# A change to a kernel

A Trainium2 kernel in Tile for eight cores. Each change is traced through the code before it is run; then its result is given, and at the end why.

## The inputs

From the reference program:

~~~python
kernel_name = 'mk_prb_d1_jaxref_r8_add70f'
~~~

The reference program's inputs, by name, type and shape, before any split over the cores:

~~~text
L0_attn_hidden_states: bfloat16 [4, 1024, 128]
L0_attn_W_q: bfloat16 [128, 128]
L0_attn_W_k: bfloat16 [128, 128]
L0_attn_W_v: bfloat16 [128, 128]
L0_attn_W_b: bfloat16 [128, 4]
L0_attn_conv_w_q: bfloat16 [128, 4]
L0_attn_conv_w_k: bfloat16 [128, 4]
L0_attn_conv_w_v: bfloat16 [128, 4]
L0_attn_fir_short_w: bfloat16 [4, 32, 3]
L0_attn_fir_long_w: bfloat16 [4, 32, 31]
L0_attn_W_fuse1: bfloat16 [512, 256]
L0_attn_b_fuse1: bfloat16 [256]
L0_attn_W_fuse2: bfloat16 [256, 16]
L0_attn_b_fuse2: bfloat16 [16]
L0_attn_others_log_tau: bfloat16 [4]
L0_attn_norm_w: bfloat16 [32]
L0_attn_W_o: bfloat16 [128, 128]
L0_ffn_Wgate: bfloat16 [128, 8]
L0_ffn_bgate: bfloat16 [8]
L0_ffn_W1: bfloat16 [8, 128, 256]
L0_ffn_b1: bfloat16 [8, 256]
L0_ffn_W2: bfloat16 [8, 128, 256]
L0_ffn_b2: bfloat16 [8, 256]
L0_ffn_Wg: bfloat16 [8, 256, 256]
L0_ffn_bg: bfloat16 [8, 256]
L0_ffn_Wl: bfloat16 [8, 256, 256]
L0_ffn_bl: bfloat16 [8, 256]
L0_ffn_W3: bfloat16 [8, 256, 128]
L0_ffn_b3: bfloat16 [8, 128]
~~~

## The kernel

This version passes the check below.

~~~python
import numpy as np
import ml_dtypes
import concourse.bass as bass
import concourse.tile as tile
from concourse import mybir
from concourse.libnrt import PhysicalAddress
from concourse.replica_groups import get_dma_mask_from_physical, logical_to_physical_core_id
BF = mybir.dt.bfloat16
F32 = mybir.dt.float32
ALU = mybir.AluOpType
AF = mybir.ActivationFunctionType
AX = mybir.AxisListType
POOL = mybir.EngineType.Pool
X = "L0_attn_hidden_states"
LEVELS = (2, 4, 8, 16, 32)
DIAG = 4096.0
HALO = 64
N = 512
def input_shard_spec():
    return {X: (("core_a", "core_b"), "hbm", None)}
def _consts():
    i = np.arange(128)
    r, c = i[:, None], i[None, :]
    blocks = {}
    blocks["ident"] = (r == c) * 1.0
    low = (r == c + 1) & (c % 2 == 0)
    blocks["m2l"] = low * 1.0 + (r == c) / DIAG
    blocks["m2u"] = low.T * 1.0 + (r == c) / DIAG
    blocks["dneg"] = (r == c) * -DIAG
    for b in LEVELS[:4]:
        same = (r // (2 * b)) == (c // (2 * b))
        blocks["mu%d" % b] = (same & ((r // b) % 2 == 0) & ((c // b) % 2 == 1)) * 1.0
    blocks["mA"] = (c >= r) * 1.0
    hb = (r // 32) == (c // 32)
    blocks["bo"] = hb * 1.0
    blocks["bo32"] = hb / 32.0
    blocks["rep"] = (r % 32 == c % 32) * 1.0
    blocks["ones"] = np.ones((128, 128))
    blocks["zero"] = np.zeros((128, 128))
    names = list(blocks)
    arr = np.concatenate([blocks[n] for n in names], axis=1).astype(ml_dtypes.bfloat16)
    return names, np.ascontiguousarray(arr)
def _route(arm, rank):
    me = int(arm) % 128
    base = arm.logical - arm.logical % 8
    phys = logical_to_physical_core_id(base + rank, arm.node_id_4)
    pa = PhysicalAddress.from_phys(phys, node_id=arm.node_id_4)
    return dict(pid=pa.pnc, routing_id=pa.rid, dma_engine_mask=get_dma_mask_from_physical(me, phys))
def kernel(tc, ins, outs):
    nc = tc.nc
    V, S, G, PE, SP = nc.vector, nc.scalar, nc.gpsimd, nc.tensor, nc.sync
    I = {k[3:]: v for k, v in ins.items()}
    x = ins[X]
    out = outs[0]
    names, arr = _consts()
    NCONST = arr.shape[1]
    cdram = nc.inline_tensor(arr, name="kconsts")
    from contextlib import ExitStack
    es = ExitStack()
    with es:
        cp = es.enter_context(tc.tile_pool(name="cp", bufs=1))
        wp = es.enter_context(tc.tile_pool(name="wp", bufs=2))
        psA = es.enter_context(tc.tile_pool(name="psA", bufs=4, space=bass.MemoryType.PSUM))
        psF = es.enter_context(tc.tile_pool(name="psF", bufs=3, space=bass.MemoryType.PSUM))
        psO = es.enter_context(tc.tile_pool(name="psO", bufs=1, space=bass.MemoryType.PSUM))
        dp = es.enter_context(tc.tile_pool(name="dp", bufs=1, space=bass.MemoryType.DRAM))
        def ct(name, shape, dt=BF):
            return cp.tile(shape, dt, name=name)
        def pa(dt=F32):
            return psA.tile([128, 512], dt, name="pa", tag="pa")
        def py_():
            return pa()[:, 0:256]
        def pf(dt=F32):
            return psF.tile([128, 512], dt, name="pf", tag="pf")
        x_h = ct("x_h", [HALO, 128])
        x_snd = ct("x_snd", [HALO, 128])
        recvS = ct("recvS", [128, 128])
        recv = ct("recv", [128, 8, 512])
        out_sb = ct("out_sb", [128, 4, 128])
        x_tm = ct("x_tm", [128, 4, 128])
        SP.dma_start(out=x_tm[:], in_=x[0].rearrange("(p t) d -> p t d", t=4))
        S.dma_start(out=x_snd[:], in_=x[0, 512 - HALO:512, :])
        ltau = ct("ltau", [128, 4])
        S.dma_start(out=ltau[:], in_=I["attn_others_log_tau"][:].partition_broadcast(128))
        wz = ct("wz", [128, 512])
        V.memset(wz[:].bitcast(F32), 0.0)
        G.memset(x_h[:].bitcast(F32), 0.0)
        G.memset(recvS[:].bitcast(F32), 0.0)
        G.memset(recv[:, 0:3].bitcast(F32), 0.0)
        V.memset(recv[:, 3:8].bitcast(F32), 0.0)
        ccm = es.enter_context(tc.collective(replica_groups=[list(range(8))], shared_outs=[x_h[:], recvS[:], recv[:]], sems=4))
        semH, semS, semO0, semO1 = ccm.sems
        S.preload_act_table_set("natural_log_exp_and_others")
        po = psO.tile([128, 512], F32, name="po", tag="po")
        for i in range(10):
            PE.matmul(po[:], lhsT=wz[:, 0:128], rhs=wz[:], start=True, stop=True)
        epsb = ct("epsb", [128, 4], F32)
        for i, v in enumerate((1e-5, 2e-6, 1e-6, 0.0)):
            V.memset(epsb[:, i:i + 1], v)
        def rsqrt(dst, src, ei, tmp):
            n = src.shape[0]
            S.activation(tmp, src, AF.Ln, bias=epsb[0:n, ei:ei + 1])
            return S.activation(dst, tmp, AF.Exp, scale=-0.5)
        cb = ct("cb", [128, NCONST])
        idt = ct("idt", [128, 128])
        SP.dma_start(out=idt[:], in_=cdram[:, 0:128])
        C = {n: cb[:, i * 128:(i + 1) * 128] for i, n in enumerate(names)}
        ident = idt[:]
        C["ident"] = ident
        wqkv = ct("wqkv", [128, 3, 128])
        cw = ct("cw", [128, 3, 512])
        ld = ((0, "attn_W_q", "attn_conv_w_q"), (1, "attn_W_k", "attn_conv_w_k"), (2, "attn_W_v", "attn_conv_w_v"))
        for i, w, c in (ld[1], ld[0], ld[2]):
            SP.dma_start(out=wqkv[:, i, :], in_=I[w][:, :])
            SP.dma_start(out=cw[:, i, :], in_=I[c][:, :].rearrange("c j -> (c j)").partition_broadcast(128))
            if i == 1:
                SP.dma_start(out=cb[:], in_=cdram[:, :])
        wb = ct("wb", [128, 4])
        SP.dma_start(out=wb[:], in_=I["attn_W_b"][:, :])
        wgate = ct("wgate", [128, 8])
        SP.dma_start(out=wgate[:], in_=I["ffn_Wgate"][:, :])
        bgate = ct("bgate", [128, 8])
        SP.dma_start(out=bgate[:], in_=I["ffn_bgate"][:].partition_broadcast(128))
        fsw = ct("fsw", [128, 3])
        flw = ct("flw", [128, 31])
        SP.dma_start(out=fsw[:], in_=I["attn_fir_short_w"][:, :, :].rearrange("h c j -> (h c) j"))
        SP.dma_start(out=flw[:], in_=I["attn_fir_long_w"][:, :, :].rearrange("h c j -> (h c) j"))
        W1 = ct("W1", [128, 8, 256])
        W2 = ct("W2", [128, 8, 256])
        Wg = ct("Wg", [128, 8, 2, 256])
        Wl = ct("Wl", [128, 8, 2, 256])
        W3 = ct("W3", [128, 8, 2, 128])
        b3 = ct("b3", [8, 128])
        wf1 = ct("wf1", [128, 4, 256])
        wf2 = ct("wf2", [128, 2, 16])
        bf2 = ct("bf2", [128, 16])
        nw = ct("nw", [128, 1])
        wo = ct("wo", [128, 128])
        brow = ct("brow", [66, 128])
        def load_ffn(lo, hi):
            SP.dma_start(out=W1[:, lo:hi], in_=I["ffn_W1"][lo:hi].rearrange("e h f -> h e f"))
            SP.dma_start(out=W2[:, lo:hi], in_=I["ffn_W2"][lo:hi].rearrange("e h f -> h e f"))
            for Wt, n in ((Wg, "Wg"), (Wl, "Wl"), (W3, "W3")):
                SP.dma_start(out=Wt[:, lo:hi].rearrange("h e k f -> h (e k) f"), in_=I["ffn_" + n][lo:hi].rearrange("e (k h) f -> h (e k) f", h=128))
        for i, n in enumerate(("b1", "b2", "bg", "bl")):
            SP.dma_start(out=brow[16 * i:16 * i + 16, :], in_=I["ffn_" + n][:, :].rearrange("e (k f) -> (e k) f", f=128))
        SP.dma_start(out=brow[64:66, :], in_=I["attn_b_fuse1"][:].rearrange("(k f) -> k f", f=128))
        load_ffn(0, 2)
        SP.dma_start(out=wf1[:], in_=I["attn_W_fuse1"][:, :].rearrange("(k p) f -> p k f", p=128))
        SP.dma_start(out=wf2[:], in_=I["attn_W_fuse2"][:, :].rearrange("(k p) f -> p k f", p=128))
        SP.dma_start(out=bf2[:], in_=I["attn_b_fuse2"][:].partition_broadcast(128))
        load_ffn(2, 5)
        for h in range(4):
            SP.dma_start(out=nw[32 * h:32 * h + 32, :], in_=I["attn_norm_w"][:].rearrange("(c o) -> c o", o=1))
        SP.dma_start(out=wo[:], in_=I["attn_W_o"][:, :])
        SP.dma_start(out=b3[:], in_=I["ffn_b3"][:, :])
        load_ffn(5, 8)
        for arm in tc.SwitchCoreId([POOL], n=128):
            rank = arm.logical % 8
            if rank % 2 == 0:
                ccm.remote_dma(x_h[:], x_snd[:], remote_sem=semH, **_route(arm, rank + 1))
            else:
                src = logical_to_physical_core_id(arm.logical - 1, arm.node_id_4)
                ne = bin(get_dma_mask_from_physical(src, int(arm) % 128)).count("1")
                ccm.wait_inc(semH, ne, acquire=[x_h[:]])
        hp = tc.high_priority(offset=1000000)
        hp.__enter__()
        st = ct("st", [128, 5, 6], F32)
        mv = ct("mv", [128, 5, 2], F32)
        rstd = ct("rstd", [128, 5], F32)
        for t in range(4):
            V.bn_stats(st[:, t], x_tm[:, t, :])
            V.bn_aggr(mv[:, t], st[:, t])
        lnv = ct("lnv", [128, 5], F32)
        lexp = rsqrt(rstd[:, 0:4], mv[:, 0:4, 1], 0, lnv[:, 0:4])
        xn = ct("xn", [128, 5, 128])
        for t in range(4):
            V.tensor_scalar(xn[:, t], x_tm[:, t, :], mv[:, t, 0:1], rstd[:, t:t + 1], ALU.subtract, ALU.mult)
        wf = ct("wf", [128, 3, 4, 128])
        for i in (1, 0, 2):
            G.tensor_mul(wf[:, i], wqkv[:, i, :].unsqueeze(1).to_broadcast([128, 4, 128]),
                         cw[:, i, :].rearrange("p (c j) -> p j c", j=4))
        xnT = ct("xnT", [128, HALO + N])
        xT = ct("xT", [128, N])
        px = pf(BF)
        for t in range(4):
            PE.transpose(px[:, t * 128:(t + 1) * 128], x_tm[:, t], ident)
        with tc.issue_after(lexp.ins):
            S.copy(xT[:].rearrange("d (p t) -> d t p", t=4), px[:].rearrange("d (t p) -> d t p", t=4))
        pn = pa(BF)
        for t in range(4):
            PE.transpose(pn[:, t * 128:(t + 1) * 128], xn[:, t], ident)
        xd = xnT[:, HALO:].rearrange("d (p t) -> d t p", t=4)
        V.tensor_copy(xd[:, 0:2], pn[:, 0:256].rearrange("d (t p) -> d t p", t=2))
        S.copy(xd[:, 2:4], pn[:, 256:512].rearrange("d (t p) -> d t p", t=2))
        for i in range(1):
            PE.matmul(po[:], lhsT=xn[:, 3], rhs=wz[:], start=True, stop=True)
        hst = V.bn_stats(st[0:HALO, 4], x_h[:])
        V.bn_aggr(mv[0:HALO, 4], st[0:HALO, 4])
        hexp = rsqrt(rstd[0:HALO, 4:5], mv[0:HALO, 4:5, 1], 0, lnv[0:HALO, 4:5])
        itau = ct("itau", [128, 4], F32)
        with tc.issue_after(hexp.ins):
            iexp = S.activation(itau[:], ltau[:], AF.Exp, scale=-1.0)
        with tc.issue_after(iexp.ins):
            spre = S.preload_act_table_set("silu_and_others")
        V.tensor_scalar(xn[0:HALO, 4], x_h[:], mv[0:HALO, 4, 0:1], rstd[0:HALO, 4:5], ALU.subtract, ALU.mult)
        xo = xnT[:, HALO:]
        kT = ct("kT", [128, N])
        qT = ct("qT", [128, N])
        VW = 32 + N + 4
        vT = ct("vT", [128, VW])
        def proj_main(i, mk):
            p = mk()
            for j in (3, 2, 1, 0):
                PE.matmul(p[:, 3 - j:], lhsT=wf[:, i, j], rhs=xnT[:, HALO:HALO - 3 + j + N], start=(j == 3), stop=False, skip_group_check=True)
            return p
        def proj_tail(i, p, dst):
            for j in (2, 1, 0):
                PE.matmul(p[:, 0:3 - j], lhsT=wf[:, i, j], rhs=xnT[:, HALO - 3 + j:HALO], start=False, stop=(j == 0), skip_group_check=True)
            return S.activation(dst, p[:], AF.Silu)
        pk = proj_main(1, pa)
        ph = pa(BF)
        PE.transpose(ph[:, 0:HALO], xn[0:HALO, 4], ident[0:HALO, 0:HALO])
        hcp = V.tensor_copy(xnT[:, 0:HALO], ph[:, 0:HALO])
        pq = proj_main(0, pa)
        proj_tail(1, pk, kT[:])
        proj_tail(0, pq, qT[:])
        PE.matmul(po[:], lhsT=C["zero"], rhs=xo, start=True, stop=False, skip_group_check=True)
        def tok(ap, t):
            return ap.rearrange("c (p t) -> c t p", t=4)[:, t, :]
        with tc.issue_after(hcp.ins):
            ftap = ct("ftap", [128, 34])
            V.tensor_copy(ftap[:, 0:31], flw[:])
            V.tensor_copy(ftap[:, 31:34], fsw[:])
            wcol = ct("wcol", [128, 4, 9])
            V.memset(wcol[:], 0.0)
            p = pa()
            ftm = ct("ftm", [128, 4, 34])
            V.tensor_mul(ftm[:], ftap[:].unsqueeze(1).to_broadcast([128, 4, 34]),
                         C["bo"].rearrange("p (h c) -> p h c", c=32)[:, :, 0:1].to_broadcast([128, 4, 34]))
            PE.matmul(p[:, 0:136], lhsT=C["rep"], rhs=ftm[:].rearrange("p h j -> p (h j)"), start=True, stop=True)
            pw = p[:, 0:136].rearrange("p (h j) -> p h j", h=4)
            for k in range(4):
                ks = slice(32 * k, 32 * k + 32)
                n = 8 if k < 3 else 7
                V.tensor_copy(wcol[ks, :, 0:n], pw[ks, :, k:k + 4 * n - 3:4])
                if k < 3:
                    V.tensor_copy(wcol[ks, :, 8:9], pw[ks, :, 31 + k:32 + k])
            wfir = ct("wfir", [128, 36, 32])
            G.tensor_mul(wfir[:], C["rep"][:, 0:32].unsqueeze(1).to_broadcast([128, 36, 32]),
                         wcol[:].rearrange("p h g -> p (h g)").unsqueeze(2).to_broadcast([128, 36, 32]))
        with tc.issue_after(hcp.ins):
            p = pf()
            for t in range(4):
                PE.matmul(p[:, t * 8:(t + 1) * 8], lhsT=tok(xT[:], t), rhs=wgate[:], start=True, stop=True)
            p2 = pf()
            PE.matmul(p2[:, 0:8], lhsT=C["ones"], rhs=wgate[:], start=True, stop=True)
            csg = ct("csg", [128, 8], F32)
            V.tensor_copy(csg[:], p2[:, 0:8])
            bgf = ct("bgf", [128, 8], F32)
            V.tensor_copy(bgf[:], bgate[:])
            gt = ct("gt", [128, 4, 8], F32)
            V.tensor_mul(gt[:], csg[:].unsqueeze(1).to_broadcast([128, 4, 8]), mv[:, 0:4, 0:1].to_broadcast([128, 4, 8]))
            V.tensor_tensor(gt[:], p[:, 0:32].rearrange("p (t e) -> p t e", t=4), gt[:], ALU.subtract)
        def halves(ap, b, which):
            return ap.rearrange("p t (n two b) -> p t n two b", two=2, b=b)[:, :, :, which, :]
        Uo = ct("Uo", [128, 4, 4, 4, 128])
        Yb = ct("Yb", [128, 5, 4, 4, 128])
        def zero_half(ap, b, which):
            f = ap.rearrange("p h t j -> p (h t) j").bitcast(F32)
            return G.memset(halves(f, b // 2, which), 0.0)
        zer = []
        for li, b in enumerate(LEVELS):
            if li < 4:
                zer.append(zero_half(Uo[:, li], b, 0))
                zer.append(zero_half(Yb[:, li], b, 1))
            else:
                zer.append(G.memset(Yb[:, li].bitcast(F32), 0.0))
        for z in zer:
            tc.add_manual_dep(z.ins, hst.ins.name, mybir.DependencyInfo(mybir.DependencyClass.Sync, mybir.DependencyReason.DATA))
        sqk = ct("sqk", [128, N])
        sqq = ct("sqq", [128, N])
        kp = ct("kp", [128, N])
        qn = ct("qn", [128, N])
        I32 = mybir.dt.int32
        def newton(dst, ms, w, nm):
            ni = ct(nm + "i", [128, w], I32)
            ny = ct(nm + "y", [128, w], I32)
            na = ct(nm + "a", [128, w], F32)
            nb = ct(nm + "b", [128, w], F32)
            V.tensor_single_scalar(ni[:], ms.bitcast(I32), 1, ALU.logical_shift_right)
            V.tensor_scalar(ny[:], ni[:], -1.0, 1597463007.0, ALU.mult, ALU.add)
            yc = ny[:].bitcast(F32)
            for k in range(2):
                V.tensor_mul(na[:], yc, yc)
                V.scalar_tensor_tensor(nb[:], na[:], -0.5, ms, ALU.mult, ALU.mult)
                V.scalar_tensor_tensor(dst if k == 1 else yc, nb[:], 1.5, yc, ALU.add, ALU.mult)
        boc = C["bo"].rearrange("p (h c) -> p h c", c=32)[:, :, 0]
        ms = ct("ms", [128, 48], F32)
        th = ct("thb", [128, 16], F32)
        ib = ct("ib", [128, 16], F32)
        pb = pa()
        for t in range(4):
            PE.matmul(pb[:, 4 * t:4 * t + 4], lhsT=xo[:, 128 * t:128 * t + 128], rhs=wb[:], start=True, stop=True)
        with tc.issue_after(spre.ins):
            S.activation(th[:], pb[:, 0:16], AF.Tanh, scale=0.5)
        V.tensor_scalar(th[:], th[:], 0.5, 0.5, ALU.mult, ALU.add)
        V.tensor_scalar(ms[:, 32:48], th[:], 1e-18, None, ALU.max)
        V.reciprocal(ib[:], ms[:, 32:48])
        V.tensor_mul(sqk[:], kT[:], kT[:])
        V.tensor_mul(sqq[:], qT[:], qT[:])
        V.memset(vT[:, 32 + N:], 0.0)
        pv0 = proj_main(2, pf)
        vsilu = proj_tail(2, pv0, vT[:, 32:32 + N])
        p = pf()
        for j in range(4):
            PE.matmul(p[:, 0:32], lhsT=wf[:, 2, j], rhs=xnT[:, HALO - 35 + j:HALO - 3 + j], start=(j == 0), stop=(j == 3))
        with tc.issue_after(vsilu.ins):
            vsilu = S.activation(vT[:, 0:32], p[:, 0:32], AF.Silu)
        ptk = pa(BF)
        for t in range(4):
            PE.transpose(ptk[:, t * 128:(t + 1) * 128], kT[:, t * 128:(t + 1) * 128], ident)
        pss = pa()
        for t in range(4):
            PE.matmul(pss[:, 4 * t:4 * t + 4], lhsT=sqk[:, 128 * t:128 * t + 128], rhs=boc, start=True, stop=True)
        for t in range(4):
            PE.matmul(pss[:, 16 + 4 * t:16 + 4 * t + 4], lhsT=sqq[:, 128 * t:128 * t + 128], rhs=boc, start=True, stop=True)
        bT = ct("bT", [128, 66], F32)
        p = pf(BF)
        PE.transpose(p[:, 0:66], brow[:], ident[0:66, 0:66])
        V.tensor_copy(bT[:], p[:, 0:66])
        hp.__exit__(None, None, None)
        V4 = ct("V4", [128, 4, VW - 4])
        pe4 = pf()
        for h in range(4):
            hs = slice(32 * h, 32 * h + 32)
            p = pf()
            for k in range(4):
                ks = slice(32 * k, 32 * k + 32)
                PE.matmul(p[ks, :], lhsT=ident[hs, hs], rhs=vT[hs, k:k + 512], start=True, stop=True, tile_position=(32 * h, 32 * k))
            S.copy(V4[:, h, 0:512], p[:])
        for h in range(4):
            for k in range(4):
                ks = slice(32 * k, 32 * k + 32)
                PE.matmul(pe4[ks, 32 * h:32 * h + 32], lhsT=ident[:, 32 * h:32 * h + 32], rhs=vT[:, 512 + k:544 + k], start=True, stop=True, tile_position=(0, 32 * k))
        S.copy(V4[:, :, 512:544], pe4[:, 0:128].rearrange("p (h u) -> p h u", h=4))
        fl = ct("fl", [128, N])
        fs = ct("fs", [128, N])
        for dst, gs in ((fs, (8,)), (fl, tuple(range(8)))):
            p = pf()
            for g in gs:
                u = 30 if g == 8 else 2 + 4 * g
                for h in range(4):
                    PE.matmul(p[32 * h:32 * h + 32, :], lhsT=wfir[:, 9 * h + g], rhs=V4[:, h, u:u + N], start=(g == gs[0]), stop=(g == gs[-1]), tile_position=(0, 32 * h), skip_group_check=True)
            S.copy(dst[:], p[:])
        hp = tc.high_priority(offset=1000000)
        hp.__enter__()
        i2 = names.index("m2l")
        pm = {}
        def dneg(h):
            pm[h] = pa()
            PE.matmul(pm[h][:], lhsT=C["dneg"], rhs=ident.unsqueeze(1).to_broadcast([128, 4, 128]), start=True, stop=False, skip_group_check=True)
        V.scalar_tensor_tensor(ms[:, 0:16], pss[:, 0:16], 1e-6, ib[:], ALU.add, ALU.mult)
        V.tensor_scalar(ms[:, 16:32], pss[:, 16:32], 1e-6, None, ALU.add)
        rr = ct("rr", [128, 48])
        newton(rr[:], ms[:], 48, "n1")
        dneg(0)
        dneg(1)
        Kt = ct("Kt", [128, 4, 128])
        B = ct("B", [128, 4, 4, 64])
        V.tensor_mul(Kt[:].rearrange("p t (h d) -> p t h d", h=4), ptk[:].rearrange("p (t h d) -> p t h d", t=4, h=4)[:, 0:4],
                     rr[:, 0:16].rearrange("p (t h) -> p t h", h=4).unsqueeze(3).to_broadcast([128, 4, 4, 32]))
        p = pa(BF)
        for t in range(4):
            PE.transpose(p[:, t * 128:(t + 1) * 128], Kt[:, t], ident)
        kcp = V.tensor_copy(kp[:, 0:256], p[:, 0:256])
        S.copy(kp[:, 256:512], p[:, 256:512])
        rqx = ct("rqx", [128, 16, 32])
        G.tensor_copy(rqx[:], rr[:, 16:32].unsqueeze(2).to_broadcast([128, 16, 32]))
        G.tensor_copy(B[:, :, :, 32:64], Kt[:].rearrange("p t (h d) -> p t h d", h=4))
        sbt = ct("sbt", [128, 16])
        V.tensor_mul(sbt[:], th[:], rr[:, 32:48])
        with tc.issue_after(kcp.ins):
            V.tensor_mul(gt[:], gt[:], rstd[:, 0:4].unsqueeze(2).to_broadcast([128, 4, 8]))
            V.tensor_add(gt[:], gt[:], bgf[:].unsqueeze(1).to_broadcast([128, 4, 8]))
            m8 = ct("m8", [128, 4, 8], F32)
            for t in range(4):
                V.max(m8[:, t], gt[:, t])
            dd = ct("dd", [128, 4], F32)
            V.tensor_tensor(dd[:], m8[:, :, 0], m8[:, :, 1], ALU.subtract)
            with tc.issue_after(spre.ins):
                S.activation(dd[:], dd[:], AF.Tanh, scale=0.5)
            w2 = ct("w2", [128, 4], F32)
            V.tensor_scalar(w2[:], dd[:], -0.5, 0.5, ALU.mult, ALU.add)
            g1 = ct("g1", [128, 4, 8], F32)
            g2 = ct("g2", [128, 4, 8], F32)
            V.tensor_tensor(g1[:], gt[:], m8[:, :, 0:1].to_broadcast([128, 4, 8]), ALU.is_ge)
            V.tensor_tensor(g2[:], gt[:], m8[:, :, 1:2].to_broadcast([128, 4, 8]), ALU.is_ge)
            V.tensor_mul(g1[:], g1[:], dd[:].unsqueeze(2).to_broadcast([128, 4, 8]))
            V.tensor_mul(g2[:], g2[:], w2[:].unsqueeze(2).to_broadcast([128, 4, 8]))
            comb = ct("comb", [128, 4, 8])
            V.tensor_add(comb[:], g1[:], g2[:])
        TTT = ct("TTT", [128, 4, 1024])
        def Tv(h, w):
            return TTT[:, h, 512 * w:512 * w + 512].rearrange("p (t j) -> p t j", t=4)
        nM = ct("nM", [128, 4, 4, 128])
        AT = ct("AT", [128, 4, 4, 128])
        def bct(ap):
            return ap.unsqueeze(1).to_broadcast([128, 4, ap.shape[-1]])
        def mask_half(ap, b, which):
            m = ap.rearrange("p (n two b) -> p n two b", two=2, b=b)[:, :, which, :]
            return m.unsqueeze(1).to_broadcast([128, 4, 128 // (2 * b), b])
        m2lu = cb[:, i2 * 128:(i2 + 2) * 128]
        for g in range(2):
            for h in (2 * g, 2 * g + 1):
                if h not in pm:
                    dneg(h)
            for t in range(4):
                ts = slice(128 * t, 128 * t + 128)
                for h in (2 * g, 2 * g + 1):
                    hs = slice(32 * h, 32 * h + 32)
                    PE.matmul(pm[h][:, ts], lhsT=kp[hs, ts], rhs=kp[hs, ts], start=False, stop=True, skip_group_check=True)
            for h in (2 * g, 2 * g + 1):
                S.activation(nM[:, h].rearrange("p t j -> p (t j)"), pm[h][:], AF.Copy, scale=-1.0)
                V.tensor_mul(TTT[:, h, 0:1024].rearrange("p (w t j) -> p w t j", w=2, t=4),
                             nM[:, h].unsqueeze(1).to_broadcast([128, 2, 4, 128]),
                             m2lu.rearrange("p (w j) -> p w j", w=2).unsqueeze(2).to_broadcast([128, 2, 4, 128]))
                V.tensor_mul(halves(Uo[:, 0, h], 2, 1), halves(nM[:, h], 2, 1), mask_half(C["mu2"], 2, 1))
        for li, b in enumerate(LEVELS[:4]):
            if li >= 1:
                for h in range(4):
                    G.tensor_mul(halves(Uo[:, li, h], b, 1), halves(nM[:, h], b, 1), mask_half(C["mu%d" % b], b, 1))
        p = pf(BF)
        for t in range(4):
            PE.transpose(p[:, t * 128:(t + 1) * 128], vT[:, 32 + t * 128:32 + (t + 1) * 128], ident)
        with tc.issue_after(kcp.ins):
            V.tensor_mul(B[:, :, :, 0:32], p[:].rearrange("p (t h d) -> p t h d", t=4, h=4)[:, 0:4],
                         sbt[:].rearrange("p (t h) -> p t h", h=4).unsqueeze(3).to_broadcast([128, 4, 4, 32]))
        p = pf()
        for t in range(4):
            PE.matmul(p[:, t * 128:(t + 1) * 128], lhsT=rqx[:, 4 * t:4 * t + 4].rearrange("p h c -> p (h c)"), rhs=ident, start=True, stop=True)
        with tc.issue_after(kcp.ins):
            V.tensor_mul(qn[:], qT[:], p[:])
        combT = ct("combT", [8, N])
        p = pf(BF)
        for t in range(4):
            PE.transpose(p[0:8, t * 128:(t + 1) * 128], comb[:, t], ident)
        S.copy(combT[:].rearrange("e (p t) -> e t p", t=4), p[0:8, :].rearrange("e (t p) -> e t p", t=4))
        cdr = dp.tile([8, N], BF, name="cdr")
        SP.dma_start(out=cdr[:, :], in_=combT[:])
        cbc = ct("cbc", [128, 8, N])
        SP.dma_start(out=cbc[:], in_=cdr[:, :].partition_broadcast(128))
        hp.__exit__(None, None, None)
        def bias(i, e, f):
            c = 16 * i + 2 * e + f
            return bT[:, c:c + 1]
        zz = {}
        ss = {}
        def pick(late):
            return pa() if late else pf()
        def ffn_x(e, late=False):
            z = wp.tile([128, 2, N], BF, name="z", bufs=3)
            zz[e] = z
            for f in range(2):
                fsl = slice(f * 128, (f + 1) * 128)
                p1 = pick(late)
                PE.matmul(p1[:], lhsT=W1[:, e, fsl], rhs=xo, start=True, stop=True)
                x1 = wp.tile([128, N], BF, name="x1", bufs=3)
                S.activation(x1[:], p1[:], AF.Identity, bias=bias(0, e, f))
                p2 = pick(late)
                PE.matmul(p2[:], lhsT=W2[:, e, fsl], rhs=xo, start=True, stop=True)
                if e >= EZ or f == 1:
                    x2 = wp.tile([128, N], BF, name="x2", bufs=3)
                    S.activation(x2[:], p2[:], AF.Identity, bias=bias(1, e, f))
                    (V if e >= EZ else G).tensor_mul(z[:, f], x1[:], x2[:])
                else:
                    V.scalar_tensor_tensor(z[:, f], p2[:], bias(1, e, f), x1[:], ALU.add, ALU.mult)
        def ffn_g(e, after, late=False):
            z = zz[e]
            for f in range(2):
                fsl = slice(f * 128, (f + 1) * 128)
                p1 = pf()
                for k in range(2):
                    PE.matmul(p1[:], lhsT=Wg[:, e, k, fsl], rhs=z[:, k], start=(k == 0), stop=(k == 1))
                sg = wp.tile([128, N], BF, name="sg")
                with tc.issue_after(after.ins):
                    act = S.activation(sg[:], p1[:], AF.Silu, bias=bias(2, e, f))
                sc = wp.tile([128, N], BF, name="sc", bufs=4)
                (V if e == 7 else G).tensor_mul(sc[:], sg[:], cbc[:, e])
                ss[e, f] = sc
            return act
        def ffn_l(e, late=False):
            z = zz[e]
            oo = wp.tile([128, 2, N], BF, name="oo")
            for f in range(2):
                fsl = slice(f * 128, (f + 1) * 128)
                p2 = pick(late)
                for k in range(2):
                    PE.matmul(p2[:], lhsT=Wl[:, e, k, fsl], rhs=z[:, k], start=(k == 0), stop=(k == 1))
                if 2 <= e < 7 or (e == 7 and f == 0):
                    lb = wp.tile([128, N], BF, name="lb")
                    S.activation(lb[:], p2[:], AF.Identity, bias=bias(3, e, f))
                    V.tensor_mul(oo[:, f], lb[:], ss[e, f][:])
                else:
                    V.scalar_tensor_tensor(oo[:, f], p2[:], bias(3, e, f), ss[e, f][:], ALU.add, ALU.mult)
            if e == 7:
                zz["oo"] = oo
                return
            for t in range(4):
                for f in range(2):
                    PE.matmul(po[:, t * 128:(t + 1) * 128], lhsT=tok(oo[:, f], t), rhs=W3[:, e, f], start=False, stop=False, skip_group_check=True)
        EA, EB, EZ = 3, 5, 3
        ffn_x(0)
        for t in range(4):
            PE.matmul(po[:, t * 128:(t + 1) * 128], lhsT=tok(combT[:], t), rhs=b3[:], start=False, stop=False, skip_group_check=True)
        for h in range(4):
            hs = slice(32 * h, 32 * h + 32)
            p = pf()
            for t in range(4):
                ts = slice(128 * t, 128 * t + 128)
                PE.matmul(p[:, ts], lhsT=kp[hs, ts], rhs=qn[hs, ts], start=True, stop=True)
            ATr = wp.tile([128, N], BF, name="ATr", bufs=4)
            S.copy(ATr[:], p[:])
            G.tensor_mul(AT[:, h], ATr[:].rearrange("p (t j) -> p t j", t=4), bct(C["mA"]))
        ffn_x(1)
        for e in range(EA):
            last_silu = ffn_g(e, spre)
            ffn_x(e + 2)
            ffn_l(e)
        hp = tc.high_priority(offset=1000000)
        hp.__enter__()
        def two(ap, b, which):
            return ap.rearrange("p (n two b) -> p n two b", two=2, b=b)[:, :, which, :]
        def mg_y(li, h):
            b = LEVELS[li]
            py = py_()
            yv = py.rearrange("p (t n b) -> p t n b", t=4, b=b)
            for t in range(4):
                PE.matmul(yv[:, t], lhsT=Uo[:, li, h, t] if b < 32 else nM[:, h, t], rhs=two(Tv(h, 0)[:, t], b, 0), start=True, stop=True)
            if b < 32:
                S.copy(halves(Yb[:, li, h], b, 0), yv)
            else:
                S.copy(Yb[32:64, li, h, :, 0:32], yv[32:64, :, 0])
                S.copy(Yb[96:128, li, h, :, 64:96], yv[96:128, :, 1])
        def mg_z(li, h):
            b = LEVELS[li]
            last = b == 32
            Y = Yb[:, li, h]
            pz = pa()
            pv = pz[:].rearrange("p (w t n b) -> p w t n b", w=2, t=4, b=b)
            for t in range(4):
                if not last:
                    if h % 2 == 0:
                        PE.matmul(pv[:, 0, t], lhsT=ident, rhs=two(Tv(h, 0)[:, t], b, 0), start=True, stop=False)
                    PE.matmul(pv[:, 0, t], lhsT=Tv(h, 1)[:, t], rhs=two(Y[:, t], b, 0), start=(h % 2 == 1), stop=True)
                PE.matmul(pv[:, 1, t], lhsT=Y[:, t], rhs=two(Tv(h, 1)[:, t], b, 1), start=True, stop=True)
            V.tensor_add(halves(Tv(h, 1), b, 1), halves(Tv(h, 1), b, 1), pv[:, 1])
            if not last:
                if h % 2 == 0:
                    S.copy(halves(Tv(h, 0), b, 0), pv[:, 0])
                else:
                    V.tensor_add(halves(Tv(h, 0), b, 0), halves(Tv(h, 0), b, 0), pv[:, 0])
        units = [(li, h) for li in range(5) for h in range(4)]
        mg_y(*units[0])
        for i in range(len(units)):
            if i + 1 < len(units):
                mg_y(*units[i + 1])
            mg_z(*units[i])
        Ysb = ct("Ysb", [64, 4, 4, 64])
        Ud = ct("Ud", [128, 4, 128])
        Wn = ct("Wn", [128, 4, 128])
        def uw_y(h):
            py = py_()
            pv = py.rearrange("p (t d) -> p t d", t=4)
            for t in range(4):
                PE.matmul(pv[0:64, t], lhsT=Tv(h, 1)[0:64, t, 0:64], rhs=B[0:64, t, h], start=True, stop=True)
            S.copy(Ysb[:, h], pv[0:64])
        def uw_z(h):
            pz = pa()
            zv = pz[:, 0:256].rearrange("p (t d) -> p t d", t=4)
            for t in range(4):
                PE.matmul(zv[64:128, t], lhsT=nM[0:64, h, t, 64:128], rhs=Ysb[:, h, t], start=True, stop=True, tile_position=(0, 64))
            V.tensor_add(B[64:128, :, h], B[64:128, :, h], zv[64:128])
        def uw_u(h):
            hs = slice(32 * h, 32 * h + 32)
            pu = pa()
            uv = pu[:, 0:256].rearrange("p (t d) -> p t d", t=4)
            for t in range(4):
                PE.matmul(uv[:, t], lhsT=Tv(h, 1)[:, t], rhs=B[:, t, h], start=True, stop=True)
            V.tensor_copy(Ud[:, :, hs], uv[:, :, 0:32])
            S.activation(Wn[:, :, hs], uv[:, :, 32:64], AF.Copy, scale=-1.0)
        uw_y(0)
        for h in range(4):
            if h + 1 < 4:
                uw_y(h + 1)
            uw_z(h)
            if h:
                uw_u(h - 1)
        uw_u(3)
        Gt = ct("Gt", [128, 4, 128])
        Nt = ct("Nt", [128, 4, 128])
        p = pa()
        for t in range(4):
            PE.matmul(p[:, t * 128:(t + 1) * 128], lhsT=Wn[:, t], rhs=Kt[:, t], start=True, stop=False)
            PE.matmul(p[:, t * 128:(t + 1) * 128], lhsT=ident, rhs=ident, start=False, stop=True)
        V.tensor_mul(Gt[:], p[:].rearrange("p (t j) -> p t j", t=4), bct(C["bo"]))
        p = pa()
        for t in range(4):
            PE.matmul(p[:, t * 128:(t + 1) * 128], lhsT=Kt[:, t], rhs=Ud[:, t], start=True, stop=True)
        V.tensor_mul(Nt[:], p[:].rearrange("p (t j) -> p t j", t=4), bct(C["bo"]))
        qt = ct("qt", [128, N])
        p = pa()
        for t in range(4):
            for h in range(4):
                PE.matmul(p[32 * h:32 * h + 32, t * 128:(t + 1) * 128], lhsT=Wn[:, t, 32 * h:32 * h + 32], rhs=AT[:, h, t], start=True, stop=True, tile_position=(0, 32 * h))
        V.tensor_add(qt[:], qn[:], p[:])
        pd = pa()
        PE.matmul(pd[:], lhsT=C["zero"], rhs=qn[:], start=True, stop=False, skip_group_check=True)
        for t in range(4):
            ts = slice(128 * t, 128 * t + 128)
            for h in range(4):
                PE.matmul(pd[32 * h:32 * h + 32, ts], lhsT=Ud[:, t, 32 * h:32 * h + 32], rhs=AT[:, h, t], start=False, stop=False, tile_position=(0, 32 * h), skip_group_check=True)
        SPt = [None]
        xs = ct("SP1", [128, 256])
        p = pa()
        PE.matmul(p[:, 0:128], lhsT=Gt[:, 0], rhs=ident, start=True, stop=True)
        S.copy(xs[:, 128:256], p[:, 0:128])
        V.tensor_copy(xs[:, 0:128], Nt[:, 0])
        SPt.append(xs)
        for t in range(1, 4):
            w = 256 if t < 3 else 128
            xs2 = ct("SP%d" % (t + 1), [128, 256])
            p = pa()
            PE.matmul(p[:, 0:w], lhsT=Gt[:, t], rhs=SPt[t][:, 0:w], start=True, stop=True)
            V.tensor_add(xs2[:, 0:128], p[:, 0:128], Nt[:, t])
            if t < 3:
                S.copy(xs2[:, 128:256], p[:, 128:256])
            SPt.append(xs2)
        Send = SPt[4][:, 0:128]
        for arm in tc.SwitchCoreId([POOL], n=128):
            rank = arm.logical % 8
            if rank % 2 == 0:
                r = _route(arm, rank + 1)
                ccm.remote_dma(recvS[:], Send, remote_sem=semS, **r)
            else:
                src = logical_to_physical_core_id(arm.logical - 1, arm.node_id_4)
                ne = bin(get_dma_mask_from_physical(src, int(arm) % 128)).count("1")
                ccm.wait_inc(semS, ne, acquire=[recvS[:]])
        qp = ct("qp", [128, N])
        V.tensor_copy(qp[:, 0:128], qt[:, 0:128])
        p = pa()
        for t in range(1, 4):
            PE.matmul(p[:, t * 128:(t + 1) * 128], lhsT=SPt[t][:, 128:256], rhs=qt[:, t * 128:(t + 1) * 128], start=True, stop=True)
        S.copy(qp[:, 128:512], p[:, 128:512])
        for t in range(1, 4):
            ts = slice(128 * t, 128 * t + 128)
            PE.matmul(pd[:, ts], lhsT=SPt[t][:, 0:128], rhs=qt[:, ts], start=False, stop=False, skip_group_check=True)
        PE.matmul(pd[:], lhsT=recvS[:], rhs=qp[:], start=False, stop=True, skip_group_check=True)
        dT = ct("dT", [128, N])
        S.activation(dT[:], pd[:], AF.Copy)
        hid = B[:].rearrange("p (f t) h d -> p f (t h d)", f=2)
        for f in range(2):
            p = pa()
            for k, r in enumerate((xo, fs[:], fl[:], dT[:])):
                PE.matmul(p[:], lhsT=wf1[:, k, f * 128:(f + 1) * 128], rhs=r, start=(k == 0), stop=(k == 3))
            with tc.issue_after(last_silu.ins):
                gel = S.activation(hid[:, f], p[:], AF.Gelu, bias=bT[:, 64 + f:65 + f])
        p = pa()
        for t in range(4):
            for f in range(2):
                PE.matmul(p[:, t * 16:(t + 1) * 16], lhsT=hid[:, f, t * 128:(t + 1) * 128], rhs=wf2[:, f], start=(f == 0), stop=(f == 1))
        lg = ct("lg", [128, 4, 4, 4], F32)
        V.tensor_add(lg[:].rearrange("p t h j -> p t (h j)"), p[:, 0:64].rearrange("p (t c) -> p t c", t=4), bct(bf2[:]))
        zt = ct("zt", [128, 16, 4], F32)
        lgv = lg[:].rearrange("p t h j -> p (t h) j")
        V.tensor_mul(zt[:, :, 0:3].rearrange("p (t h) j -> p t h j", t=4), lg[:, :, :, 0:3],
                     itau[:].unsqueeze(1).unsqueeze(3).to_broadcast([128, 4, 4, 3]))
        mx = ct("mx", [128, 16], F32)
        V.tensor_reduce(mx[:], zt[:, :, 0:3], axis=AX.X, op=ALU.max)
        V.tensor_tensor(zt[:, :, 0:3], zt[:, :, 0:3], mx[:].unsqueeze(2).to_broadcast([128, 16, 3]), ALU.subtract)
        V.tensor_copy(zt[:, :, 3:4], lgv[:, :, 3:4])
        th = ct("tg", [128, 16, 4], F32)
        S.activation(th[:], zt[:], AF.Tanh, scale=0.5)
        den = ct("den", [128, 16, 3], F32)
        ex = ct("ex", [128, 16, 3], F32)
        V.tensor_scalar(den[:], th[:, :, 0:3], -1.0, 1.0, ALU.mult, ALU.add)
        V.reciprocal(den[:], den[:])
        V.scalar_tensor_tensor(ex[:], th[:, :, 0:3], 1.0, den[:], ALU.add, ALU.mult)
        sm = ct("sm", [128, 16], F32)
        V.tensor_reduce(sm[:], ex[:], axis=AX.X, op=ALU.add)
        pr = ct("pr", [128, 16], F32)
        V.tensor_scalar(pr[:], th[:, :, 3], 0.5, 0.5, ALU.mult, ALU.add)
        pv_ = ct("pv_", [128, 16], F32)
        V.tensor_scalar(pv_[:], pr[:], 0.09, 0.9, ALU.mult, ALU.add)
        V.tensor_mul(pv_[:], pv_[:], pr[:])
        wgt = ct("wgt", [128, 16], F32)
        V.tensor_scalar(wgt[:], pv_[:], -1.0, 1.0, ALU.mult, ALU.add)
        V.reciprocal(sm[:], sm[:])
        V.tensor_mul(wgt[:], wgt[:], sm[:])
        pp = ct("pp", [128, 16, 4])
        V.tensor_mul(pp[:, :, 0:3], ex[:], wgt[:].unsqueeze(2).to_broadcast([128, 16, 3]))
        V.tensor_copy(pp[:, :, 3], pv_[:])
        ppr = TTT[:, 0:2].rearrange("p a (j t h c) -> p (a j) t h c", j=2, t=4, h=4)
        for j in range(4):
            (V if j % 2 else G).tensor_copy(ppr[:, j].rearrange("p t h c -> p (t h) c"), pp[:, :, j].unsqueeze(2).to_broadcast([128, 16, 32]))
        acc = nM[:].rearrange("p h t j -> p h (t j)")
        for j, src in enumerate((fs[:], fl[:], dT[:], vT[:, 32:32 + N])):
            p = pa()
            for t in range(4):
                PE.matmul(p[:, t * 128:(t + 1) * 128], lhsT=ppr[:, j, t].rearrange("p h c -> p (h c)"), rhs=ident, start=True, stop=True)
            V.tensor_mul(acc[:, j], src, p[:])
        o = ct("o", [128, N])
        osum = pa()
        for j in range(4):
            PE.matmul(osum[:], lhsT=ident, rhs=acc[:, j], start=(j == 0), stop=(j == 3))
        osq = ct("osq", [128, N])
        S.activation(osq[:], osum[:], AF.Square)
        S.copy(o[:], osum[:])
        p = pa()
        for t in range(4):
            PE.matmul(p[:, 4 * t:4 * t + 4], lhsT=osq[:, t * 128:(t + 1) * 128], rhs=C["bo32"].rearrange("p (h c) -> p h c", c=32)[:, :, 0], start=True, stop=True)
        ms = ct("ms2", [128, 16], F32)
        V.tensor_scalar(ms[:], p[:, 0:16], 1e-5, None, ALU.add)
        rms = ct("rms", [128, 16])
        newton(rms[:], ms[:], 16, "n2")
        rmsr = ct("rmsr", [128, 16, 32])
        V.tensor_copy(rmsr[:], rms[:].unsqueeze(2).to_broadcast([128, 16, 32]))
        orn = pa()
        for t in range(4):
            PE.matmul(orn[:, t * 128:(t + 1) * 128], lhsT=rmsr[:, 4 * t:4 * t + 4].rearrange("p h c -> p (h c)"), rhs=ident, start=True, stop=True)
        on = ct("on", [128, N])
        V.tensor_mul(on[:], o[:], orn[:])
        hp.__exit__(None, None, None)
        nwf = ct("nwf", [128, 1], F32)
        V.tensor_copy(nwf[:], nw[:])
        won = ct("won", [128, 128])
        V.tensor_scalar(won[:], wo[:], nwf[:], None, ALU.mult)
        for e in range(EA, 8):
            ffn_g(e, gel)
            if e + 2 < 8:
                ffn_x(e + 2, e >= EB)
            ffn_l(e, e >= EB)
        outv = out_sb[:].rearrange("p t d -> p (t d)")
        xv = x_tm[:].rearrange("p t d -> p (t d)")
        for t in range(4):
            PE.matmul(po[:, t * 128:(t + 1) * 128], lhsT=tok(on[:], t), rhs=won[:], start=False, stop=False, skip_group_check=True)
        last = zz["oo"]
        for t in range(4):
            for f in range(2):
                PE.matmul(po[:, t * 128:(t + 1) * 128], lhsT=tok(last[:, f], t), rhs=W3[:, 7, f], start=False, stop=(t == 3 and f == 1), skip_group_check=True)
        for hf in range(2):
            cs = slice(256 * hf, 256 * hf + 256)
            V.tensor_add(outv[:, cs], xv[:, cs], po[:, cs])
        of = out[:, :, :].rearrange("b s d -> (b s) d").rearrange("(r p t) d -> p r (t d)", r=8, t=4)
        for hf, sem in ((0, semO0), (1, semO1)):
            cs = slice(256 * hf, 256 * hf + 256)
            for arm in tc.SwitchCoreId([POOL], n=128):
                rank = arm.logical % 8
                if rank:
                    ccm.remote_dma(recv[:, rank, cs], outv[:, cs], remote_sem=sem, **_route(arm, 0))
                else:
                    tot = 0
                    for r in range(1, 8):
                        src = logical_to_physical_core_id(arm.logical + r, arm.node_id_4)
                        tot += bin(get_dma_mask_from_physical(src, int(arm) % 128)).count("1")
                    ccm.wait_inc(sem, tot, acquire=[recv[:, :, cs]])
        for hf in range(2):
            cs = slice(256 * hf, 256 * hf + 256)
            SP.dma_start(out=of[:, 0, cs], in_=outv[:, cs])
        for hf in range(2):
            cs = slice(256 * hf, 256 * hf + 256)
            SP.dma_start(out=of[:, 1:8, cs], in_=recv[:, 1:8, cs])
~~~

## The check

Each version is built for the chip and then run in the instruction-level simulator with its race detector on. The run must end, and the outputs must be finite and agree with the reference within bounds. A version can fail by a data race, a semaphore race, a deadlock, NaN or inf, wrong values, a read of memory that it has not written, or a refusal by the build. The simulator fills memory that was never written with NaN and refuses most reads of bytes that still belong to an earlier tile. Tile gives a tile its slot at its first write; tiles of one tag take their slots in the order in which the code first writes them, while other ready work may be reordered; a deadlock over slots is found when the kernel is built.

## Change 1, to the kernel above

~~~diff
--- before.py
+++ after.py
@@ -60,18 +60,27 @@
     with es:
         cp = es.enter_context(tc.tile_pool(name="cp", bufs=1))
         wp = es.enter_context(tc.tile_pool(name="wp", bufs=2))
-        psA = es.enter_context(tc.tile_pool(name="psA", bufs=4, space=bass.MemoryType.PSUM))
-        psF = es.enter_context(tc.tile_pool(name="psF", bufs=3, space=bass.MemoryType.PSUM))
+        psA = es.enter_context(tc.tile_pool(name="psA", bufs=1, space=bass.MemoryType.PSUM))
+        psF = es.enter_context(tc.tile_pool(name="psF", bufs=1, space=bass.MemoryType.PSUM))
         psO = es.enter_context(tc.tile_pool(name="psO", bufs=1, space=bass.MemoryType.PSUM))
         dp = es.enter_context(tc.tile_pool(name="dp", bufs=1, space=bass.MemoryType.DRAM))
         def ct(name, shape, dt=BF):
             return cp.tile(shape, dt, name=name)
+        rot = {"pa": 0, "pf": 0}
+        held = set()
+        def bank(pool, nm, n, dt):
+            i = rot[nm]
+            while (nm, i % n) in held:
+                i += 1
+            rot[nm] = i + 1
+            w = 512
+            return pool.tile([128, w], dt, name="%s%d" % (nm, i), offset=2048 * (i % n))
         def pa(dt=F32):
-            return psA.tile([128, 512], dt, name="pa", tag="pa")
+            return bank(psA, "pa", 4, dt)
         def py_():
             return pa()[:, 0:256]
         def pf(dt=F32):
-            return psF.tile([128, 512], dt, name="pf", tag="pf")
+            return bank(psF, "pf", 3, dt)
         x_h = ct("x_h", [HALO, 128])
         x_snd = ct("x_snd", [HALO, 128])
         recvS = ct("recvS", [128, 128])
@@ -615,6 +624,7 @@
                 PE.matmul(p[32 * h:32 * h + 32, t * 128:(t + 1) * 128], lhsT=Wn[:, t, 32 * h:32 * h + 32], rhs=AT[:, h, t], start=True, stop=True, tile_position=(0, 32 * h))
         V.tensor_add(qt[:], qn[:], p[:])
         pd = pa()
+        held.add(("pa", (rot["pa"] - 1) % 4))
         PE.matmul(pd[:], lhsT=C["zero"], rhs=qn[:], start=True, stop=False, skip_group_check=True)
         for t in range(4):
             ts = slice(128 * t, 128 * t + 128)
@@ -658,6 +668,7 @@
         PE.matmul(pd[:], lhsT=recvS[:], rhs=qp[:], start=False, stop=True, skip_group_check=True)
         dT = ct("dT", [128, N])
         S.activation(dT[:], pd[:], AF.Copy)
+        held.clear()
         hid = B[:].rearrange("p (f t) h d -> p f (t h d)", f=2)
         for f in range(2):
             p = pa()
~~~

### Trace

1. The diff, hunk by hunk.
- `psA` goes from `bufs=4` to `bufs=1`, and `psF` from 3 to 1.
- `bank` is added. It takes counter `rot[nm]`, skips residues in `held`, and makes a `[128, 512]` tile named `pa<i>` or `pf<i>` at `offset=2048 * (i % n)`. `pa()` uses n = 4 and `pf()` uses n = 3.
- After `pd = pa()`, the residue of `pd` enters `held`.
- After the `dT` activation, `held.clear()` runs.
- No semaphore, DMA, SBUF tile or arithmetic operand is altered.

2. Space and bank edges. The `pa` offsets are 0, 2048, 4096 and 6144, each with 2048 bytes of F32, ending at 8192. The `pf` offsets are 0, 2048 and 4096, ending at 6144. `po` takes 2048. The sum is 16384 bytes, which is the 8 banks of 2 KiB in the Trainium skill's PSUM page. BF tiles use 1024 bytes from a bank start. No matmul output crosses a bank. Would the many names each ask for a bank? Each carries an explicit offset, so the footprint is the union of the offsets, and it fits exactly.

3. Names. `rot[nm] = i + 1` also follows a skip, so no index repeats. The read and write objects are still the Python variables `p`, `pk`, `pm[h]` and so on, so no read moves to another name.

4. What changes in effect: previously a tile could take any free slot; now a tile must have the tile first written before it at its offset gone, in plain rotation tile i-4 (or i-3). Does any tile outlive its turn? The `pa` calls by hand:
- 0 `pn`, 1 `pk`, 2 `ph`, 3 `pq`, 4 the FIR tap tile, 5 `pb`, 6 `ptk`, 7 `pss`. Tile 4 is in bank 0, and `pn` is drained by the two `xd` copies. Tile 5 needs `pk`, drained by the `kT` Silu. Tile 6 needs `ph`, drained by `hcp`. Tile 7 needs `pq`, drained by the `qT` Silu, which also feeds `sqq`.
- 8 `pm[0]`, 9 `pm[1]`. Tile 8 needs the tap tile, drained by the `wcol` copies. Tile 9 needs `pb`, drained by Tanh.
- 10, the `kp` transposes, needs `ptk`. The `Kt` multiply is its only reader, and the transposes themselves need `Kt`. No cycle.

5. `pm[0]` and `pm[1]` are long-lived. `dneg(2)` is 11 in bank 3; `pss` was last read by the two `ms` operations that precede `newton`. `dneg(3)` is 12 in bank 0, where `pm[0]` sits. Its last read is `S.activation(nM[:, h]...)` at g = 0, in code before the g = 1 calls. That activation needs only `kp` and tile 8. It closes.

6. Merge loop. `mg_y` of unit 0 is 13 in bank 1, after `pm[1]` is read. Then y1 = 14, z0 = 15, y2 = 16, z1 = 17, and so on to 52 after 20 + 20 tiles. A middle trip: y10 = 32 in bank 0 needs z7+... numbering gives z_i = 15 + 2i and y_i = 12 + 2i for i >= 1, so tile 32 is y10 and tile 28 is y8. `Yb[:, 8]` was copied before z8 = 31. z_i at 15 + 2i needs z_(i-2), whose adds come earlier. No y waits for a z that waits on it. The last is z19 = 52, after y19 = 50.

7. `uw` stage: y0 53, y1 54, z0 55, y2 56, z1 57, u0 58, y3 59, z2 60, u1 61, z3 62, u2 63, u3 64. Each is drained inside its own function. Gt 65, Nt 66, qt 67, `pd` 68.

8. `pd` stays open through the state chain and the exchange. `rot` is 69, so `held` gets (69 - 1) % 4 = 0, which is 68 % 4. SP1 is 69 in bank 1, t = 1 is 70, t = 2 is 71, and t = 3 would be 72 in bank 0. That would wait on `pd`, while `pd` needs `recvS` and `qp`; the `while` makes it 73 in bank 1. Tile 69 has been copied into `xs` by then. The `qp` tile is 74 in bank 2, after tile 70. The hold prevents the cycle.

9. After the clear: hid f = 0 is 75 in bank 3, and tile 71 is drained. f = 1 is 76 in bank 0, after `dT` has read `pd`. Logits 77, acc 78 to 81, `osum` 82, sums 83, `orn` 84. `osum` in bank 2 needs tile 78, read by `acc[:, 0]`, which `osum` needs anyway. Late experts run 85 to 94, each drained before four more are made.

10. `pf`: 0 `px`, 1 gate, 2 `p2`, 3 `pv0`, 4 v head, 5 `bT`, 6 `pe4`, 7 to 10 the four h tiles, 11 and 12 FIR, 13 to 15 the priority trio, 16 onward the experts, with the four tiles for `AT` at 20 to 23. Tile 3 needs `px` read by `xT`. Tile 4 needs gate, read by the `gt` subtract.

11. `pe4` is created before 7 to 10 but written after them. Tile 9 (h = 2) shares bank 0. Does it wait on the unwritten `pe4`? A slot is given at first write, so tile 9 takes the bank, is copied to `V4`, and `pe4` follows. Even with the reverse order, `pe4` needs only `vT` and `ident`, so the data form no cycle.

12. Can a late tile take a bank ahead of its turn now that the tags differ? `ffn_x(7, True)` writes tile 85 in bank 1 from only `W1` and `xo`. If it ran before tile 77, its drain would need an `x1` slot behind expert 6. Expert 6 needs the `z` of expert 3, which `ffn_g(3, gel)` frees only after Gelu. An early grab could therefore starve the priority chain. With overlapping accesses ordered as traced, tile 85's write follows tile 81's release and this closes. Dependency tracking on fixed offsets is the mechanism relied on.

13. Bank collisions and bits. The skill warns that two engines on one bank and quadrant collide. Each reuse follows a drained tile of the same bank. Opening matmuls use `start=True`, so stale written bits are cleared; `pk` and `pd` keep `start=True` on their first matmul too. Inside a tile the groups are as before, and `pd` shares its bank with nobody until `dT`.

14. Forecast: the rotation meets no tile still alive when followed in code order. The riskiest access is SP t = 3 beside the open `pd`, closed by `held`. The residual doubt is step 12, a slot deadlock at build if distinct names at one offset may be filled out of turn.

Verdict before the run: it passes the check (chance of passing: 66 in 100).

### Result

The version passed the check.

## Why change 1 passed

A near version deadlocked:

~~~text
concourse.bass_interp.DeadlockException: Deadlock detected!
Tile pa72_1443 (needed by I-1444, InstMatmult from kernel.py::640) is waiting for a slot of tag 'offset=0 bytes=2048 bufs=1 align_bytes=32' of pool 'psA' (bufs=1); all of that tag's slots are held by pa68_1409.
Tile pf55_1727 (needed by I-1728, InstMatmult from kernel.py::477) is waiting for a slot of tag 'offset=2048 bytes=2048 bufs=1 align_bytes=32' of pool 'psF' (bufs=1); all of that tag's slots are held by pf52_1708.
Tile pf56_1732 (needed by I-1733, InstMatmult from kernel.py::473) is waiting for a slot of tag 'offset=4096 bytes=2048 bufs=1 align_bytes=32' of pool 'psF' (bufs=1); all of that tag's slots are held by pf53_1715.
[cut]
~~~

From that version to this one:

~~~diff
--- before.py
+++ after.py
@@ -68,6 +68,9 @@
             return cp.tile(shape, dt, name=name)
         rot = {"pa": 0, "pf": 0}
+        held = set()
         def bank(pool, nm, n, dt):
             i = rot[nm]
+            while (nm, i % n) in held:
+                i += 1
             rot[nm] = i + 1
             w = 512
@@ -622,4 +625,5 @@
         V.tensor_add(qt[:], qn[:], p[:])
         pd = pa()
+        held.add(("pa", (rot["pa"] - 1) % 4))
         PE.matmul(pd[:], lhsT=C["zero"], rhs=qn[:], start=True, stop=False, skip_group_check=True)
         for t in range(4):
@@ -665,4 +669,5 @@
         dT = ct("dT", [128, N])
         S.activation(dT[:], pd[:], AF.Copy)
+        held.clear()
         hid = B[:].rearrange("p (f t) h d -> p f (t h d)", f=2)
         for f in range(2):
~~~

The place most likely to break is the bank of `pd`. `pd` is `pa68`, residue 0, and it stays open until `S.activation(dT[:], pd[:], AF.Copy)`. That activation needs the matmul on `recvS`. The exchange block before it reads `Send`, which is `SPt[4][:, 0:128]`, made from the t = 3 tile of the state chain.

Without a hold the chain takes 69, 70, 71 and 72, and 72 % 4 = 0. The near version's message names that pair: `pa72_1443` waits for 'offset=0' of `psA`, held by `pa68_1409`. The slot's release therefore waits on work behind the tile that wants it. That the dependency returns through `Send` and the exchange block is likely; the message does not print it. The `pf55` and `pf56` waits are likely downstream, behind Silu work ordered after `gel`.

`held.add(("pa", (rot["pa"] - 1) % 4))` records 68 % 4 = 0, and the `while` turns 72 into 73, bank 1, whose tile 69 is drained by `S.copy` into SP1. `held.clear()` comes after `dT`, so tile 76 takes bank 0 behind that read. The deciding rule comes from the message: the tag string is made of the offset, the size, bufs=1 and align_bytes=32, and one open tile blocks every later tile of that tag.

The trace in hindsight. The forecast was right; step 8 decided it, and the counts 68, 72 and 73 recount correctly, the first two confirmed by the message.

Step 6: "`Yb[:, 8]` was copied". That axis has 5 entries; unit 8 is `Yb[:, 2, 0]`.

Step 12: "now that the tags differ". The tag string holds the offset and the byte size but not the tile's name, so tiles 81 and 85, both F32 at one offset, share it and are first written in code order. Tile 85 cannot pass 81. Also "which `ffn_g(3, gel)` frees": the last reader of that `z` is `ffn_l(3)`.

Step 14 rested on the same guess about distinct names, and the message's tag string settles it. The pass settles the slot doubt at build and in the simulator; no chip run is shown.

To carry over. When free slots are replaced by a fixed rotation over offsets, number the tiles and check that no later tile needed to finish a long-lived one, here the accumulator `pd`, lands on that tile's offset; here the hold ends only after its last read.
